# Patch-token transformer layer: pooling, attention and GELU feed-forward on image batches

A Trainium2 kernel in raw Bass, and a series of changes to it. Each change is traced through the code, then its result is given.

The kernel takes 64 images in 16 groups of four and runs four stages of the work in a software pipeline, so that iteration n handles group n in stage 0 and groups n-1 to n-3 in the later stages. SP loads image strips into `xs`; VectorE sums patches, takes the score maxima and forms the attention context; TensorE does all matmuls and transposes into the eight banks of `ps`; ScalarE evacuates `ps` and evaluates `Exp` and the GELU; GPSIMD does the normalisation products and the low-order parts `h_lo` and `w1_lo`. The tables `PE_ORDER`, `ACT_ORDER`, `POOL_ORDER` and `DVE_ORDER` fix at which step of an iteration each engine issues each piece, with 12 slots per iteration on VectorE and 48 steps on the others, and the `*_SETUP` tables place one-time weight preparation among these steps. Every crossing from one engine to another is ordered by a counting semaphore, so a wait must be met by work that is not queued behind it.

## The inputs

The reference program's inputs, by name, type and shape:

~~~text
x: float32 [64, 12, 224, 224]
L0_tok_channel_weights: float32 [12, 192]
L0_attn_W_qkv: float32 [192, 576]
L0_attn_b_qkv: float32 [576]
L0_ffn_w_fc: float32 [768, 192]
L0_ffn_b_fc: float32 [768]
L0_ffn_w_proj: float32 [192, 768]
L0_ffn_b_proj: float32 [192]
L0_ffn_alpha_e: float32 [3]
L0_ffn_alpha_r: float32 [3]
~~~

## The kernel

This version passes the check below. Parts that the changes do not touch are left out, as marked.

~~~python
from contextlib import ExitStack
import numpy as np
import concourse.bass as bass
from concourse import mybir
F32 = mybir.dt.float32
F32R = mybir.dt.float32r
I32 = mybir.dt.int32
ALU = mybir.AluOpType
ACT = mybir.ActivationFunctionType
AX = mybir.AxisListType
IMAGES, CHANNELS, SIDE = 64, 12, 224
PATCH = 16
GRID = SIDE // PATCH
TOKENS = GRID * GRID
EMBED = 192
HIDDEN = 768
EPS = 1e-5
EMBED_CHOICES = (96, 144, 192)
RATIO_CHOICES = (2, 3, 4)
MIXES = len(EMBED_CHOICES) * len(RATIO_CHOICES)
GROUP = 4
GROUPS = IMAGES // GROUP
Q = 32
HALF = TOKENS // 2
PLANES = 16
TILES = GROUP * CHANNELS // PLANES
RUNS, RUN = 4, PATCH // 4
HALF_GRID = GRID // 2
PIECES = ((0, 2), (2, 4), (4, 6), (6, 7))
E2 = EMBED // 2
HT = HIDDEN // 128
PAIR_TOKENS = 2 * TOKENS
ONE_P = CHANNELS
CTX = CHANNELS
ONE_U = 2 * CHANNELS
BASIS = ONE_U + 1
ONE_F = BASIS
MAX_P = Q - 1
COLS = GROUP * CHANNELS
SEL_AT = 128
MASK_G = SEL_AT + TILES * 2 * COLS
MASK_S, ONE_B, LO_ACT, LO_W = MASK_G + 128, MASK_G + 256, MASK_G + 384, MASK_G + 385
QUADRANT = LO_W + 1
FULL = QUADRANT + GROUP
ROW_P, ROW_C, ROW_ONE_U, ROW_ONE_P, ROW_ONE_F, ROW_IN = 0, 128, 256, 384, 512, 640
ROW_OUT = ROW_IN + EMBED
ROW_48 = ROW_OUT + HIDDEN
ROWS = ROW_48 + COLS
PAIR_MASK = TILES * 2 * 128
PAIRED = PAIR_MASK + COLS
SLOTS = len(PIECES) * TILES
STEPS = 4 * SLOTS
LAG = 3
MAGIC = float(0x5F3759DF)
PE_ORDER = {
    "loop": {
        "sum_rows": (31, 47), "turn_phat": 61, "apply_a": 63, "scores": 65, "turn_max": 72, "scores_t": 73, "weigh": 77,
        "turn_context": 79, "turn_u": 82, "apply_g2": 87, "turn_uhat": 116,
        "hidden": (123, 124, 130, 132, 134, 137, 140, 141, 143, 145, 148, 148),
        "project": (139, 142, 147, 148, 148, 152, 153, 154, 154, 156, 157, 159, 161, 163, 165, 166, 168, 169, 170,
            171, 172, 179, 181, 185),
    },
    0: {
        "hidden": (122, 123, 130, 136, 139, 141, 143, 143, 143, 145, 148, 148),
    },
    13: {
        "project": (139, 142, 146, 147, 151, 157, 157, 157, 157, 157, 157, 159, 161, 163, 165, 166, 168, 169, 173,
            175, 178, 182, 183, 183),
    },
    14: {
        "project": (138, 141, 146, 147, 150, 151, 152, 153, 154, 155, 156, 158, 165, 165, 165, 166, 168, 168, 172,
            174, 178, 180, 183, 183),
    },
    15: {
        "hidden": (122, 123, 129, 131, 134, 136, 136, 140, 142, 145, 148, 152),
        "project": (138, 141, 143, 147, 150, 151, 152, 153, 154, 155, 156, 156, 157, 159, 161, 162, 164, 165, 169,
            171, 175, 177, 181, 181),
    },
}
ACT_ORDER = {
    "loop": {
        "copy_p_tok": 48, "copy_phat": 60, "copy_b": 61, "copy_max": 68, "exponentials": 69, "copy_context": 74,
        "copy_u": 79, "copy_uhat": 115, "gelu": (124, 124, 132, 133, 134, 141, 141, 141, 142, 146, 154, 156),
        "take_out": (147, 150, 155, 160, 167, 167, 182, 185),
    },
}
POOL_ORDER = {
    "loop": {
        "p_into_u": 65, "keep_u": (109, 143),
        "low_part": (123, 123, 123, 123, 124, 124, 124, 133, 136, 145, 157, 157),
    },
}
DVE_ORDER = {
    "loop": {
        "maxima": 17, "context": 20, "low_parts": 30,
    },
    0: {
        "low_parts": 31,
    },
    1: {
        "maxima": 18,
    },
}
PE_SETUP = {"basis": (0, 32), "gram": (1, 5), "f": (1, 23), "w1": (1, 38)}
ACT_SETUP = {"basis": (0, 41), "f": (1, 38), "w1": (1, 44)}
DVE_SETUP = {"centre": (0, 0), "gram": (0, 1), "scores": (0, 5), "biases": (0, 9), "basis": (1, 0),
             "g2": (1, 0), "f": (1, 9)}
def constants():
    full = np.zeros((128, FULL), np.float32)
    full[:, :128] = np.eye(128)
    plane, half = np.arange(128) // (2 * RUNS), np.arange(128) // RUNS % 2
    for t in range(TILES):
        for p in range(128):
            full[p, SEL_AT + COLS * (2 * t + half[p]) + PLANES * t + plane[p]] = 1.0
    block = np.kron(np.eye(GROUP), np.ones((Q, Q)))
    full[:, MASK_G:MASK_G + 128] = block / EMBED
    full[:, MASK_S:MASK_S + 128] = block / np.sqrt(EMBED)
    for b in range(GROUP):
        full[Q * b + ONE_P, ONE_B + Q * b + MAX_P] = 1.0
    quadrant = np.arange(128) // Q
    full[:, LO_ACT] = -(quadrant % 2)
    full[:, LO_W] = -(quadrant // 2)
    full[:, QUADRANT:] = np.kron(np.eye(GROUP), np.ones((Q, 1)))
    rows = np.zeros((CHANNELS, ROWS), np.float32)
    for b in range(GROUP):
        for c in range(CHANNELS):
            rows[c, ROW_P + Q * b + c] = 1.0
            rows[c, ROW_C + Q * b + CTX + c] = 1.0
            rows[c, ROW_48 + CHANNELS * b + c] = 1.0
        rows[0, ROW_ONE_U + Q * b + ONE_U] = 1.0
        rows[0, ROW_ONE_P + Q * b + ONE_P] = 1.0
        rows[0, ROW_ONE_F + Q * b + ONE_F] = 1.0
    for i, e in enumerate(EMBED_CHOICES):
        for j, r in enumerate(RATIO_CHOICES):
            k = len(RATIO_CHOICES) * i + j
            rows[k, ROW_IN:ROW_IN + e] = 1.0
            rows[k, ROW_OUT:ROW_OUT + r * e] = 1.0
    paired = np.zeros((COLS, PAIRED), np.float32)
    for t in range(TILES):
        for p in range(128):
            paired[PLANES * t + plane[p], 128 * (2 * t + half[p]) + p] = 1.0
    paired[:, PAIR_MASK:] = np.kron(np.eye(GROUP), np.ones((CHANNELS, CHANNELS))) / EMBED
    return full, rows, paired
def build(nc, x, cw, wqkv, bqkv, wfc, bfc, wproj, bproj, alpha_e, alpha_r, const_full, const_rows, const_paired, out):
    with ExitStack() as ctx:
        def sb(name, shape, dt=F32):
            return ctx.enter_context(nc.sbuf_tensor(name, shape, dt))
        def sem(name):
            return ctx.enter_context(nc.semaphore(name))
        cf = sb("cf", [128, FULL])
        cr = sb("cr", [CHANNELS, ROWS])
        cw_sb = sb("cw_sb", [CHANNELS, EMBED])
# ... lines 153 to 155 left out
        bqkv_sb = sb("bqkv_sb", [1, 3 * EMBED])
        bfc_sb = sb("bfc_sb", [1, HIDDEN])
        wproj_sb = sb("wproj_sb", [E2, 2, HIDDEN])
        bproj_sb = sb("bproj_sb", [1, EMBED])
        alpha_sb = sb("alpha_sb", [MIXES, 2])
# ... lines 161 to 163 left out
        cwt_48 = sb("cwt_48", [E2, 2, COLS])
        gram_48 = sb("gram_48", [COLS, COLS])
        qkt = sb("qkt", [E2, 4, 128])
        basis_mean = sb("basis_mean", [128, 1])
        basis_t = sb("basis_t", [E2, 2, 128])
        sel_gram = sb("sel_gram", [128, TILES, 2, 2, COLS])
        score_mat = sb("score_mat", [128, 128])
        g2 = sb("g2", [128, 128])
        resid = sb("resid", [128, GROUP, EMBED])
        f_stack = sb("f_stack", [128, HIDDEN], F32R)
        w1_hi = sb("w1_hi", [128, HT, EMBED], F32R)
        w1_lo = sb("w1_lo", [128, HT, EMBED], F32R)
        xs = sb("xs", [128, TILES, HALF_GRID, RUN * SIDE])
        pooled = sb("pooled", [128, TILES, HALF])
        p_tok = sb("p_tok", [HALF, 2, GROUP, CHANNELS])
        context_rows = sb("context_rows", [128, TOKENS])
        u_tok = sb("u_tok", [HALF, 2, GROUP, Q])
        phat_tok = sb("phat_tok", [HALF, 2, GROUP, Q])
        uhat_tok = sb("uhat_tok", [HALF, 2, GROUP, 4, Q])
        prod = sb("prod", [HALF, 2, 2, GROUP, BASIS])
        stat = sb("stat", [HALF, 4, 2, 2 * GROUP])
        newton = sb("newton", [HALF, 2, 2 * GROUP])
        phat_rows = sb("phat_rows", [128, TOKENS])
        b_rows = sb("b_rows", [128, TOKENS])
        probs_t = sb("probs_t", [HALF, GROUP, 2, TOKENS])
        three_halves = sb("three_halves", [HALF, 2, 2 * GROUP])
        zero = sb("zero", [128, 1])
        row_inv = sb("row_inv", [HALF, 2, GROUP])
        u_rows = sb("u_rows", [128, TOKENS])
        u_kept = [sb("u_kept0", [128, TOKENS]), sb("u_kept1", [128, TOKENS])]
        uhat_hi = sb("uhat_hi", [128, GROUP * TOKENS], F32R)
        uhat_stack = sb("uhat_stack", [128, GROUP * TOKENS], F32R)
        h_f32 = sb("h_f32", [128, 4, PAIR_TOKENS])
        h_hi = sb("h_hi", [128, 2, HT, PAIR_TOKENS], F32R)
        h_lo = sb("h_lo", [128, 2, HT, PAIR_TOKENS], F32R)
        out_sb = sb("out_sb", [128, 2, GROUP, EMBED])
        coef = probs_t[0:E2].rearrange("p b h k -> p (b h k)")[:, 0:2 * HIDDEN].rearrange("p (k h) -> p k h", k=2)
        w0t = h_f32[0:E2].rearrange("p s c -> p (s c)")[:, 0:2 * HIDDEN].rearrange("p (k h) -> p k h", k=2)
        cwt = prod[0:E2].rearrange("p n h b r -> p (n h b r)")[:, 0:256].rearrange("p (k c) -> p k c", k=2)
        wfc_sb = out_sb[:].rearrange("p h b e -> p (h b) e")[:, 0:HT, :]
        paired_sb = h_f32[0:COLS].rearrange("p s c -> p (s c)")[:, 0:PAIRED]
        w1_f32 = h_f32[:].rearrange("p s c -> p (s c)")[:, 0:HT * EMBED].rearrange("p (t e) -> p t e", t=HT)
        basis_sb, basis_c = out_sb[:, 1, 2, :], out_sb[:, 1, 3, :]
        f_hi = uhat_hi[:, 0:HIDDEN]
        ps = ctx.enter_context(nc.psum_tensor("ps", [128, 8, 512], F32))
        HB, OB = 4, 6
        x_landed = [sem(f"x_landed{slot}") for slot in range(SLOTS)]
        cf_landed = sem("cf_landed")
        cr_landed = sem("cr_landed")
        cw_landed = sem("cw_landed")
        wqkv_landed = sem("wqkv_landed")
        mix_landed = sem("mix_landed")
        wfc_landed = sem("wfc_landed")
        wproj_landed = sem("wproj_landed")
        setup_pe = sem("setup_pe")
        setup_act = sem("setup_act")
        setup_dve = sem("setup_dve")
        setup_pool = sem("setup_pool")
        setup_pool_self = sem("setup_pool_self")
        scored = sem("scored")
        reduced = sem("reduced")
        pool_summed = sem("pool_summed")
        p_tok_ready = sem("p_tok_ready")
        stat_steps = sem("stat_steps")
        newton_steps = sem("newton_steps")
        phat_tok_ready = sem("phat_tok_ready")
        phat_turned = sem("phat_turned")
        phat_rows_ready = sem("phat_rows_ready")
# ... lines 232 to 268 left out
        def first(n):
            return is_step(n, 0)
        def order(table, m):
            return {**table["loop"], **table.get(m, {})} if isinstance(m, int) else table["loop"]
        def is_step(n, k):
            return isinstance(n, int) and n == k
        def run(engine, iteration, start=0):
            for n in range(start, GROUPS + LAG):
                if n == LAG:
                    with engine.Fori(LAG, GROUPS) as i:
                        iteration(i, set(range(LAG + 1)))
                elif n < LAG or n >= GROUPS:
                    iteration(n, {k for k in range(LAG + 1) if 0 <= n - k < GROUPS})
        @block.sync
        def _(sp):
            def load(n, slot):
                t, piece = divmod(slot, len(PIECES))
                for i in range(*PIECES[piece]):
                    sp.dma_start(xs[:, t, i, :],
                                 x_tiles[n, 2 * PLANES * t:2 * PLANES * (t + 1), :, i, :]).then_inc(x_landed[slot], 16)
            def reload(n, slot):
                sp.wait_ge(reduced, SLOTS * (n - 1) + slot + 1)
                load(n, slot)
            def send(m, half):
                sp.wait_ge(out_ready, 8 * m + 4 * half + 4)
                sp.dma_start(out_tiles[2 * m + half],
                             out_sb[0:HALF, half].rearrange("p (b h) e -> p b h e", b=2)).then_inc(out_sent[half], 16)
            def iteration(n, on, loads=True):
                for slot in range(SLOTS):
                    if loads:
                        reload(n + 1, slot)
                    if slot == 4 and 3 in on:
                        send(n - 3, 0)
                    if slot == 10 and 3 in on:
                        send(n - 3, 1)
            sp.dma_start(cr[:], const_rows).then_inc(cr_landed, 16)
            sp.dma_start(cw_sb[:], cw).then_inc(cw_landed, 16)
            sp.dma_start(cf[:], const_full).then_inc(cf_landed, 16)
            sp.dma_start(paired_sb, const_paired).then_inc(cf_landed, 16)
            sp.dma_start(alpha_sb[:, 0:1], alpha_e).then_inc(mix_landed, 16)
# ... lines 309 to 330 left out
        def _(dve):
            def reduce_piece(n, slot):
                t, piece = divmod(slot, len(PIECES))
                low, high = PIECES[piece]
                dve.wait_ge(x_landed[slot], 16 * (high - low) * n + 16 * (high - low))
                if piece == 0 and not first(n):
                    dve.wait_ge(pool_summed, 2 * n - 1 if t < 2 else 2 * n)
                rows = xs[:, t, low:high, :].rearrange("p i (r j k) -> p i j r k", r=RUN, k=PATCH)
                dve.tensor_reduce(pooled[:, t, GRID * low:GRID * high].rearrange("p (i j) -> p i j", j=GRID), rows,
                                  AX.XY, ALU.add).then_inc(reduced, 1)
            def statistics(n, norm1, norm2):
                at = 4 * (n - 1)
# ... lines 343 to 365 left out
                dve.wait_ge(stat_steps, at + 2)
                dve.tensor_scalar(stat[:, 1], stat[:, 0], EPS, None, ALU.add).then_inc(stat_steps, 1)
                dve.wait_ge(stat_steps, at + 3)
                dve.tensor_scalar(stat[:, 3], stat[:, 1], -0.5, None, ALU.mult)
                dve.tensor_scalar(stat[:, 2].bitcast(I32), stat[:, 1].bitcast(I32), -0.5, MAGIC,
                                  ALU.mult, ALU.add).then_inc(stat_steps, 1)
            def maxima(m):
                for b in range(GROUP):
                    dve.wait_ge(scores_ready, 4 * m + b + 1)
                    dve.tensor_reduce(phat_tok[:, :, b, MAX_P],
                                      ps[0:HALF, b, 0:PAIR_TOKENS].rearrange("p (h k) -> p h k", h=2),
                                      AX.X, ALU.max, negate=True).then_inc(max_ready, 1)
            def context(m):
                dve.wait_ge(context_ready, m + 1)
                sums = ps[0:HALF, 1, 256:512].rearrange("p (h b r) -> p h b r", h=2, b=GROUP)
                dve.reciprocal(row_inv[:], sums[:, :, :, ONE_P]).then_inc(row_inv_ready, 1)
                dve.wait_ge(row_inv_ready, m + 1)
                for h in range(2):
                    last = dve.tensor_tensor(u_tok[:, h, :, CTX:ONE_U], sums[:, h, :, 0:CHANNELS],
                                             row_inv[:, h, :].unsqueeze(2).broadcast_to([HALF, GROUP, CHANNELS]),
                                             ALU.mult)
                last.then_inc(u_tok_ready, 1)
            def low_parts(f):
                dve.wait_ge(uhat_hi_ready, f + 1)
                if not first(f):
                    dve.wait_ge(hidden_summed, 12 * f)
                for k in range(2):
                    last = dve.scalar_tensor_tensor(
                        out=uhat_stack[:, PAIR_TOKENS * k:PAIR_TOKENS * (k + 1)],
                        in0=uhat_hi[:, PAIR_TOKENS * k:PAIR_TOKENS * (k + 1)].bitcast(F32),
                        scalar=cf[:, LO_ACT:LO_ACT + 1], in1=ps[:, HB + k, 0:PAIR_TOKENS],
                        op0=ALU.mult, op1=ALU.add)
                last.then_inc(uhat_ready, 1)
            def setup_centre():
                dve.wait_ge(cw_landed, 16)
                dve.tensor_reduce(cw_mean[:], cw_sb[:], AX.X, ALU.add, negate=True).then_inc(setup_dve, 1)
                dve.wait_ge(setup_dve, 1)
                dve.tensor_scalar(cw_mean[:], cw_mean[:], 1.0 / EMBED, None, ALU.mult).then_inc(setup_dve, 1)
                dve.wait_ge(setup_dve, 2)
                dve.tensor_scalar(cwc[:], cw_sb[:], cw_mean[:], None, ALU.add).then_inc(setup_dve, 1)
                dve.wait_ge(mix_landed, 32)
                dve.tensor_tensor(mix[:], alpha_sb[:, 0:1], alpha_sb[:, 1:2], ALU.mult).then_inc(setup_dve, 1)
                dve.wait_ge(setup_dve, 4)
                dve.wait_ge(cr_landed, 16)
                dve.tensor_scalar(mix_in[:], cr[0:MIXES, ROW_IN:ROW_IN + EMBED], mix[:], None,
                                  ALU.mult).then_inc(setup_dve, 1)
            def setup_gram():
                dve.wait_ge(cf_landed, 32)
                dve.tensor_copy(sel_gram[:, :, :, 0, :].rearrange("p t h c -> p (t h) c"),
                                cf[:, SEL_AT:MASK_G].rearrange("p (t c) -> p t c", c=COLS))
                dve.wait_ge(setup_pe, PE_G1)
                dve.tensor_tensor(gram_48[:], ps[0:COLS, 0, 0:COLS], paired_sb[:, PAIR_MASK:],
                                  ALU.mult).then_inc(setup_dve, 1)
            def setup_scores():
                dve.wait_ge(setup_pe, PE_A)
                dve.tensor_tensor(score_mat[:], ps[:, 1, 0:128], cf[:, MASK_S:MASK_S + 128],
                                  ALU.mult).then_inc(scored, 1)
                dve.wait_ge(scored, 1)
                dve.tensor_tensor(score_mat[:], score_mat[:], cf[:, ONE_B:ONE_B + 128], ALU.add).then_inc(setup_dve, 1)
            def setup_biases():
                dve.wait_ge(setup_pe, PE_W0T)
                dve.wait_ge(wfc_landed, 32)
                dve.wait_ge(wproj_landed, 32)
                for k in range(2):
                    dve.tensor_tensor(bfc_sb[0:1, 384 * k:384 * (k + 1)], bfc_sb[0:1, 384 * k:384 * (k + 1)],
                                      ps[0:1, 4 + k, 0:384], ALU.mult)
                dve.tensor_tensor(bproj_sb[:], bproj_sb[:], ps[0:1, 6, 0:EMBED], ALU.mult).then_inc(setup_dve, 1)
            def setup_basis():
                dve.wait_ge(setup_pe, PE_BASIS)
                for b in range(GROUP):
                    dve.tensor_scalar(resid[:, b], ps[:, 3, 256:256 + EMBED], cf[:, QUADRANT + b:QUADRANT + b + 1],
                                      None, ALU.mult)
                dve.tensor_copy(basis_sb, ps[:, 3, 0:EMBED]).then_inc(setup_dve, 1)
                dve.wait_ge(setup_dve, DVE_BASIS)
                dve.tensor_reduce(basis_mean[:], basis_sb, AX.X, ALU.add, negate=True).then_inc(setup_dve, 1)
                dve.wait_ge(setup_dve, 10)
                dve.tensor_scalar(basis_mean[:], basis_mean[:], 1.0 / EMBED, None, ALU.mult).then_inc(setup_dve, 1)
                dve.wait_ge(setup_dve, 11)
                dve.tensor_scalar(basis_c, basis_sb, basis_mean[:], None, ALU.add).then_inc(setup_dve, 1)
            def setup_g2():
                dve.wait_ge(setup_pe, PE_G2)
                dve.tensor_tensor(g2[:], ps[:, 1, 0:128], cf[:, MASK_G:MASK_G + 128], ALU.mult).then_inc(setup_dve, 1)
            def setup_f():
                dve.wait_ge(setup_act, ACT_FHI)
                for k in range(2):
                    last = dve.scalar_tensor_tensor(
                        out=f_stack[:, 384 * k:384 * (k + 1)], in0=f_hi[:, 384 * k:384 * (k + 1)].bitcast(F32),
                        scalar=cf[:, LO_W:LO_W + 1], in1=ps[:, 4 + k, 0:384], op0=ALU.mult, op1=ALU.add)
                last.then_inc(setup_dve, 1)
            SETUP = {"centre": setup_centre, "gram": setup_gram, "scores": setup_scores, "biases": setup_biases,
                     "basis": setup_basis, "g2": setup_g2, "f": setup_f}
            def iteration(n, on):
                for slot in range(SLOTS):
# ... lines 459 to 465 left out
                    for k in sorted(on, reverse=True):
                        m, now = n - k, SLOTS * k + slot
                        at = order(DVE_ORDER, m)
                        if now == at["maxima"]:
                            maxima(m)
                        if now == at["context"]:
                            context(m)
                        if now == at["low_parts"]:
                            low_parts(m)
            run(dve, iteration)
        @block.tensor
        def _(pe):
            def mm(o, a, b, start=True, stop=True):
                return pe.matmul(o, a, b, start=start, stop=stop)
            def setup():
                pe.wait_ge(cr_landed, 16)
                pe.wait_ge(setup_dve, DVE_CWC)
                for k in range(2):
                    mm(ps[0:E2, 2, COLS * k:COLS * (k + 1)], cwc[:, E2 * k:E2 * (k + 1)],
# ... lines 485 to 493 left out
                last.then_inc(setup_pe, 1)
                pe.wait_ge(setup_dve, DVE_GRAM)
                for t in range(2 * TILES):
                    last = mm(ps[:, 1, COLS * t:COLS * (t + 1)], paired_sb[:, 128 * t:128 * (t + 1)], gram_48[:])
# ... lines 498 to 508 left out
                last.then_inc(setup_pe, 1)
                pe.wait_ge(setup_dve, DVE_MIX)
                for k in range(2):
                    for j in range(2):
# ... lines 513 to 528 left out
            def setup_basis():
                pe.wait_ge(setup_act, ACT_W0T)
                pe.wait_ge(setup_dve, DVE_BIAS)
                for at in (0, 256):
                    o = ps[:, 3, at:at + EMBED]
                    mm(o, cr[:, ROW_P:ROW_P + 128], cw_sb[:], True, False)
                    for k in range(2):
                        mm(o, cwt_ctx[:, k, :], wqkv_sb[:, k, 2 * EMBED:3 * EMBED], False, False)
                    last = mm(o, cr[0:1, ROW_ONE_U:ROW_ONE_U + 128], bqkv_sb[0:1, 2 * EMBED:3 * EMBED], False, at == 0)
                    if at:
                        last = mm(o, cr[0:1, ROW_ONE_U:ROW_ONE_U + 128], bproj_sb[0:1, :], False, True)
                last.then_inc(setup_pe, 1)
            def setup_gram():
                pe.wait_ge(setup_dve, DVE_CENTRED)
                for k in range(2):
                    last = pe.transpose(ps[0:E2, 2, 128 * k:128 * (k + 1)], basis_c[:, E2 * k:E2 * (k + 1)], ident)
                last.then_inc(setup_pe, 1)
                pe.wait_ge(setup_act, ACT_BT)
                for k in range(2):
                    last = mm(ps[:, 1, 0:128], basis_t[:, k, :], basis_t[:, k, :], k == 0, k == 1)
                last.then_inc(setup_pe, 1)
            def setup_f():
                pe.wait_ge(setup_pool, POOL_W0T)
                for j in range(2):
                    o = ps[:, 4 + j, 0:384]
                    for k in range(2):
                        mm(o, basis_t[:, k, :], w0t[:, k, 384 * j:384 * (j + 1)], k == 0, False)
                    last = mm(o, cr[0:1, ROW_ONE_F:ROW_ONE_F + 128], bfc_sb[0:1, 384 * j:384 * (j + 1)], False, True)
                last.then_inc(setup_pe, 1)
            def setup_w1():
                pe.wait_ge(setup_pool, POOL_WPROJ)
                pe.wait_ge(setup_dve, DVE_F)
                for t in range(HT):
                    for k in range(2):
                        at = EMBED * (t % 2) + E2 * k
                        last = pe.transpose(ps[:, (4, 6, 7)[t // 2], at:at + E2], wproj_sb[:, k, 128 * t:128 * (t + 1)],
                                            ident[0:E2, 0:E2])
                last.then_inc(setup_pe, 1)
            def sum_rows(n, part):
                o = ps[0:HALF, 0, 0:4 * COLS]
                for t in ((0, 1), (2,))[part]:
                    pe.wait_ge(reduced, SLOTS * n + len(PIECES) * (t + 1))
                    last = mm(o, pooled[:, t, :], sel_gram[:, t].rearrange("p h g c -> p (h g c)"), t == 0, t == 2)
                last.then_inc(pool_summed, 1)
            def turn_phat(m):
                pe.wait_ge(phat_tok_ready, 3 * m + 3)
                for h in range(2):
                    last = pe.transpose(ps[:, 0, HALF * h:HALF * (h + 1)],
                                        phat_tok[:, h].rearrange("p b r -> p (b r)"), ident[0:HALF, 0:HALF])
                last.then_inc(phat_turned, 1)
            def apply_a(m):
                pe.wait_ge(phat_rows_ready, m + 1)
                mm(ps[:, 0, 0:TOKENS], score_mat[:], phat_rows[:]).then_inc(b_summed, 1)
            def scores(m):
                pe.wait_ge(b_rows_ready, m + 1)
                if first(m):
                    pe.wait_ge(setup_dve, DVE_G2)
                for h in range(2):
                    for b in range(GROUP):
                        last = mm(ps[0:HALF, b, TOKENS * h:TOKENS * (h + 1)],
                                  phat_rows[Q * b:Q * (b + 1), HALF * h:HALF * (h + 1)], b_rows[Q * b:Q * (b + 1), :])
                        if h == 1:
                            last.then_inc(scores_ready, 1)
            def turn_max(m):
                pe.wait_ge(max_ready, 4 * m + 4)
                for h in range(2):
                    last = pe.transpose(ps[:, 0, HALF * h:HALF * (h + 1)],
                                        phat_tok[:, h].rearrange("p b r -> p (b r)"), ident[0:HALF, 0:HALF])
                last.then_inc(max_turned, 1)
            def scores_t(m):
                pe.wait_ge(max_rows_ready, m + 1)
                for b in range(GROUP):
                    for k in range(2):
                        last = mm(ps[0:HALF, b, TOKENS * k:TOKENS * (k + 1)],
                                  b_rows[Q * b:Q * (b + 1), HALF * k:HALF * (k + 1)], phat_rows[Q * b:Q * (b + 1), :])
                    last.then_inc(scores_t_ready, 1)
            def weigh(m):
                pe.wait_ge(probs_t_ready, 4 * m + 4)
                for k in range(2):
                    for b in range(GROUP):
                        last = mm(ps[Q * b:Q * (b + 1), 1, 0:TOKENS], phat_tok[:, k, b, :], probs_t[:, b, k, :],
                                  k == 0, k == 1)
                last.then_inc(context_summed, 1)
            def turn_context(m):
                pe.wait_ge(context_rows_ready, m + 1)
                for h in range(2):
                    last = pe.transpose(ps[0:HALF, 1, 256 + 128 * h:256 + 128 * (h + 1)],
                                        context_rows[:, HALF * h:HALF * (h + 1)], ident)
                last.then_inc(context_ready, 1)
            def turn_u(m):
                pe.wait_ge(u_tok_ready, m + 1)
                pe.wait_ge(p_in_u_ready, m + 1)
                for h in range(2):
                    last = pe.transpose(ps[:, 2, HALF * h:HALF * (h + 1)],
                                        u_tok[:, h].rearrange("p b r -> p (b r)"), ident[0:HALF, 0:HALF])
                last.then_inc(u_turned, 1)
            def apply_g2(m):
                pe.wait_ge(u_rows_ready, m + 1)
                for h in range(2):
                    last = mm(ps[0:HALF, 1, 128 * h:128 * (h + 1)], u_rows[:, HALF * h:HALF * (h + 1)], g2[:])
                last.then_inc(g2_summed, 1)
            def turn_uhat(m):
                pe.wait_ge(uhat_tok_ready, 2 * m + 2)
                if first(m):
# ... lines 633 to 642 left out
            def hidden(f, unit):
                if unit == 0:
                    pe.wait_ge(uhat_ready, f + 1)
                if not (first(f) and unit < 2):
                    pe.wait_ge(gelu_done, 12 * f + unit - 1)
                half, t = divmod(unit, HT)
                mm(ps[:, HB + unit % 2, 0:PAIR_TOKENS], f_stack[:, 128 * t:128 * (t + 1)],
                   uhat_stack[:, PAIR_TOKENS * half:PAIR_TOKENS * (half + 1)]).then_inc(hidden_summed, 1)
            def project(f, part):
                half = part // 12
                if first(f) and part == 0:
# ... lines 654 to 671 left out
            SETUP = {"basis": setup_basis, "gram": setup_gram, "f": setup_f, "w1": setup_w1}
# ... lines 673 to 713 left out
        def _(act):
            def setup():
# ... lines 716 to 725 left out
                act.copy(coef[:, :, 0:384], ps[0:E2, 2:4, 0:384])
                act.copy(coef[:, :, 384:768], ps[0:E2, 6:8, 0:384]).then_inc(setup_act, 1)
                act.wait_ge(setup_pe, PE_W0T)
                act.copy(w0t[:, :, 0:512], ps[0:E2, 2:4, :])
                act.copy(w0t[:, :, 512:768],
                         ps[0:E2, 7, :].rearrange("p (k c) -> p k c", k=2)).then_inc(setup_act, 1)
            def setup_basis():
                act.wait_ge(setup_pe, PE_BT)
                act.copy(basis_t[:], ps[0:E2, 2, 0:256].rearrange("p (k c) -> p k c", k=2)).then_inc(setup_act, 1)
            def setup_f():
                act.wait_ge(setup_pe, PE_F)
                act.copy(f_hi.rearrange("p (k c) -> p k c", k=2), ps[:, 4:6, 0:384]).then_inc(setup_act, 1)
            def setup_w1():
                act.wait_ge(setup_pe, PE_W1)
                act.copy(w1_f32[:, 0:2, :], ps[:, 4, 0:384].rearrange("p (t e) -> p t e", t=2))
                act.copy(w1_f32[:, 2:6, :].rearrange("p (a t) e -> p a (t e)", a=2), ps[:, 6:8, 0:384])
                act.copy(w1_hi[:, 0:2, :], ps[:, 4, 0:384].rearrange("p (t e) -> p t e", t=2))
                act.copy(w1_hi[:, 2:6, :].rearrange("p (a t) e -> p a (t e)", a=2),
                         ps[:, 6:8, 0:384]).then_inc(setup_act, 1)
            def copy_p_tok(m):
                act.wait_ge(pool_summed, 2 * m + 2)
                if not first(m):
                    act.wait_ge(p_in_u_ready, m)
                sums = ps[0:HALF, 0, 0:4 * COLS].rearrange("p (h g c) -> p h g c", h=2, g=2)
                act.copy(p_tok[:].rearrange("p h b r -> p h (b r)"), sums[:, :, 0, :]).then_inc(p_tok_ready, 1)
            def copy_phat(m):
                act.wait_ge(phat_turned, m + 1)
                act.copy(phat_rows[:], ps[:, 0, 0:TOKENS]).then_inc(phat_rows_ready, 1)
            def copy_b(m):
                act.wait_ge(b_summed, m + 1)
                act.copy(b_rows[:], ps[:, 0, 0:TOKENS]).then_inc(b_rows_ready, 1)
            def copy_max(m):
                act.wait_ge(max_turned, m + 1)
                act.copy(phat_rows[:], ps[:, 0, 0:TOKENS]).then_inc(max_rows_ready, 1)
            def exponentials(m):
                for b in range(GROUP):
                    act.wait_ge(scores_t_ready, 4 * m + b + 1)
                    act.activation(probs_t[:, b].rearrange("p k q -> p (k q)"), ps[0:HALF, b, 0:PAIR_TOKENS],
                                   ACT.Exp).then_inc(probs_t_ready, 1)
            def copy_context(m):
                act.wait_ge(context_summed, m + 1)
                act.copy(context_rows[:], ps[:, 1, 0:TOKENS]).then_inc(context_rows_ready, 1)
            def copy_u(m):
                act.wait_ge(u_turned, m + 1)
                if not first(m):
                    act.wait_ge(u_kept_ready[0], m)
                act.copy(u_rows[:], ps[:, 2, 0:TOKENS]).then_inc(u_rows_ready, 1)
            def copy_uhat(m):
                act.wait_ge(uhat_turned, m + 1)
                act.copy(uhat_hi[:].rearrange("p (k c) -> p k c", k=2),
                         ps[:, HB:HB + 2, 0:PAIR_TOKENS]).then_inc(uhat_hi_ready, 1)
            def gelu(f, unit):
                half, t = divmod(unit, HT)
                if not (first(f) and unit < 4):
                    act.wait_ge(h_lo_ready, 12 * f + unit - 3)
                if t == 0 and not first(f):
                    act.wait_ge(out_summed, 8 * f - 4 + 4 * half)
                act.wait_ge(hidden_summed, 12 * f + unit + 1)
                summed = ps[:, HB + unit % 2, 0:PAIR_TOKENS]
                act.activation(h_f32[:, unit % 4, :], summed, ACT.Gelu_apprx_tanh)
                act.activation(h_hi[:, half, t, :], summed, ACT.Gelu_apprx_tanh).then_inc(gelu_done, 1)
            def take_out(f, unit):
                half, tile = divmod(unit, 4)
                act.wait_ge(out_summed, 8 * f + 4 * half + tile + 1)
                if tile == 0 and not first(f):
                    act.wait_ge(out_sent[half], 16 * f)
                act.copy(out_sb[0:HALF, half, tile, :], ps[0:HALF, OB + tile % 2, 0:EMBED]).then_inc(out_ready, 1)
            SETUP = {"basis": setup_basis, "f": setup_f, "w1": setup_w1}
# ... lines 794 to 826 left out
        def _(pool):
            def setup():
# ... lines 829 to 832 left out
                pool.wait_ge(setup_pool_self, 4)
                pool.memset(phat_tok[:, :, :, ONE_P:ONE_P + 1], 1.0).then_inc(setup_pool_self, 1)
                pool.memset(u_tok[:, :, :, ONE_U:ONE_U + 1], 1.0).then_inc(setup_pool_self, 1)
                pool.memset(uhat_tok[:, :, :, :, ONE_F:ONE_F + 1].rearrange("p h b c r -> p (h b) c r"),
# ... lines 837 to 840 left out
                pool.wait_ge(setup_act, ACT_W0T)
                pool.tensor_tensor(w0t, w0t, coef, ALU.mult).then_inc(setup_pool, 1)
                pool.wait_ge(wproj_landed, 32)
                pool.tensor_tensor(wproj_sb[:], wproj_sb[:], coef, ALU.mult).then_inc(setup_pool, 1)
            def setup_w1():
                pool.wait_ge(setup_act, ACT_W1)
                pool.tensor_tensor(w1_lo[:], w1_f32, w1_hi[:].bitcast(F32), ALU.subtract).then_inc(setup_pool, 1)
            inv_std = stat[:, 2].rearrange("p k (h b) -> p k h b", h=2)
            def inverse_roots(n):
# ... lines 850 to 852 left out
                for step in range(3):
                    pool.tensor_tensor(newton[:], y, y, ALU.mult).then_inc(newton_steps, 1)
                    pool.wait_ge(newton_steps, at + 4 * step + 1)
                    pool.tensor_tensor(newton[:], newton[:], h, ALU.mult).then_inc(newton_steps, 1)
                    pool.wait_ge(newton_steps, at + 4 * step + 2)
                    pool.tensor_tensor(newton[:], newton[:], three_halves[:], ALU.add).then_inc(newton_steps, 1)
                    pool.wait_ge(newton_steps, at + 4 * step + 3)
                    pool.tensor_tensor(y, y, newton[:], ALU.mult).then_inc(newton_steps, 1)
                    pool.wait_ge(newton_steps, at + 4 * step + 4)
            def scale_p(m):
                if not first(m):
                    pool.wait_ge(context_summed, m)
                for h in range(2):
                    pool.tensor_tensor(phat_tok[:, h, :, 0:CHANNELS], p_tok[:, h],
                                       inv_std[:, 0, h, :].unsqueeze(2).broadcast_to([HALF, GROUP, CHANNELS]),
                                       ALU.mult).then_inc(phat_tok_ready, 1)
                pool.memset(phat_tok[:, :, :, MAX_P:MAX_P + 1], 0.0).then_inc(phat_tok_ready, 1)
            def scale_u():
                shape = [HALF, GROUP, 4, BASIS]
                for h in range(2):
                    pool.tensor_tensor(uhat_tok[:, h, :, :, 0:BASIS],
                                       u_tok[:, h, :, 0:BASIS].unsqueeze(2).broadcast_to(shape),
                                       inv_std[:, 1, h, :].unsqueeze(2).unsqueeze(3).broadcast_to(shape),
                                       ALU.mult).then_inc(uhat_tok_ready, 1)
            def low_part(f, unit):
                half, t = divmod(unit, HT)
                pool.wait_ge(gelu_done, 12 * f + unit + 1)
                pool.tensor_tensor(h_lo[:, half, t, :], h_f32[:, unit % 4, :], h_hi[:, half, t, :].bitcast(F32),
                                   ALU.subtract).then_inc(h_lo_ready, 1)
            def p_columns(a):
                return a[:, :, :, 0:CHANNELS].rearrange("p h b r -> p (h b) r")
            zeros = zero[0:HALF, :].unsqueeze(2).broadcast_to([HALF, 2 * GROUP, CHANNELS])
            def p_into_u(m):
                if not first(m):
                    pool.wait_ge(uhat_tok_ready, 2 * m)
                pool.tensor_tensor(p_columns(u_tok), p_tok[:].rearrange("p h b r -> p (h b) r"), zeros,
                                   ALU.add).then_inc(p_in_u_ready, 1)
            def keep_u(f, half):
                if half == 0:
                    pool.wait_ge(u_rows_ready, f + 1)
                else:
                    pool.wait_ge(u_kept_ready[0], f + 1)
                if not first(f):
                    pool.wait_ge(out_summed, 8 * f - 4 + 4 * half)
                    if half == 0:
                        pool.wait_ge(u_kept_ready[1], f)
                pool.tensor_tensor(u_kept[half][:], (u_rows, u_kept[0])[half][:],
                                   zero[:].broadcast_to([128, TOKENS]), ALU.add).then_inc(u_kept_ready[half], 1)
            def iteration(n, on):
                for step in range(STEPS):
# ... lines 903 to 924 left out
def kernel(x, L0_tok_channel_weights, L0_attn_W_qkv, L0_attn_b_qkv, L0_ffn_w_fc, L0_ffn_b_fc, L0_ffn_w_proj,
# ... lines 926 to 929 left out
    arrays = {
# ... lines 931 to 934 left out
        "alpha_r": np.tile(L0_ffn_alpha_r, len(EMBED_CHOICES)).reshape(-1, 1),
# ... lines 936 to 939 left out
    args = [nc.dram_tensor(k, v.shape, F32, kind="ExternalInput").ap() for k, v in arrays.items()]
    out = nc.dram_tensor("out", (IMAGES, TOKENS, EMBED), F32, kind="ExternalOutput").ap()
# ... lines 942 to 945 left out
~~~

## The check

Each version is built for the chip and then run in the instruction-level simulator with its race detector on. The run must end, and the outputs must be finite and agree with the reference within bounds. A version can fail by a data race (a PSUM bank conflict among them), a semaphore race, a deadlock, NaN or inf, wrong values, a read of memory that it has not written, or a refusal by the build. The simulator fills memory that was never written with NaN and refuses most reads of bytes that still belong to an earlier tile.

## Change 1, to the kernel above

~~~diff
--- before.py
+++ after.py
@@ -54,11 +54,11 @@
 MAGIC = float(0x5F3759DF)
 PE_ORDER = {
     "loop": {
-        "sum_rows": (31, 47), "turn_phat": 61, "apply_a": 63, "scores": 65, "turn_max": 72, "scores_t": 73, "weigh": 77,
-        "turn_context": 79, "turn_u": 82, "apply_g2": 87, "turn_uhat": 116,
+        "sum_rows": (31, 47), "turn_phat": 61, "apply_a": 63, "scores": 65, "turn_max": 70, "scores_t": 72, "weigh": 75,
+        "turn_context": 78, "turn_u": 81, "apply_g2": 86, "turn_uhat": 116,
         "hidden": (123, 124, 130, 132, 134, 137, 140, 141, 143, 145, 148, 148),
-        "project": (139, 142, 147, 148, 148, 152, 153, 154, 154, 156, 157, 159, 161, 163, 165, 166, 168, 169, 170,
-            171, 172, 179, 181, 185),
+        "project": (139, 142, 147, 148, 148, 152, 153, 154, 154, 156, 157, 159, 161, 163, 165, 166, 168, 169, 173,
+            175, 177, 180, 182, 185),
     },
     0: {
         "hidden": (122, 123, 130, 136, 139, 141, 143, 143, 143, 145, 148, 148),
@@ -92,7 +92,7 @@
 }
 DVE_ORDER = {
     "loop": {
-        "maxima": 17, "context": 20, "low_parts": 30,
+        "maxima": 17, "context": 19, "low_parts": 30,
     },
     0: {
         "low_parts": 31,
@@ -104,7 +104,7 @@
 PE_SETUP = {"basis": (0, 32), "gram": (1, 5), "f": (1, 23), "w1": (1, 38)}
 ACT_SETUP = {"basis": (0, 41), "f": (1, 38), "w1": (1, 44)}
 DVE_SETUP = {"centre": (0, 0), "gram": (0, 1), "scores": (0, 5), "biases": (0, 9), "basis": (1, 0),
-             "g2": (1, 0), "f": (1, 9)}
+             "g2": (1, 0), "f": (1, 8)}
 def constants():
     full = np.zeros((128, FULL), np.float32)
     full[:, :128] = np.eye(128)
@@ -185,6 +185,8 @@
         newton = sb("newton", [HALF, 2, 2 * GROUP])
         phat_rows = sb("phat_rows", [128, TOKENS])
         b_rows = sb("b_rows", [128, TOKENS])
+        neg_max = sb("neg_max", [HALF, GROUP, 2])
+        probs = sb("probs", [HALF, GROUP, 2, TOKENS])
         probs_t = sb("probs_t", [HALF, GROUP, 2, TOKENS])
         three_halves = sb("three_halves", [HALF, 2, 2 * GROUP])
         zero = sb("zero", [128, 1])
@@ -197,7 +199,7 @@
         h_hi = sb("h_hi", [128, 2, HT, PAIR_TOKENS], F32R)
         h_lo = sb("h_lo", [128, 2, HT, PAIR_TOKENS], F32R)
         out_sb = sb("out_sb", [128, 2, GROUP, EMBED])
-        coef = probs_t[0:E2].rearrange("p b h k -> p (b h k)")[:, 0:2 * HIDDEN].rearrange("p (k h) -> p k h", k=2)
+        coef = probs[0:E2].rearrange("p b h k -> p (b h k)")[:, 0:2 * HIDDEN].rearrange("p (k h) -> p k h", k=2)
         w0t = h_f32[0:E2].rearrange("p s c -> p (s c)")[:, 0:2 * HIDDEN].rearrange("p (k h) -> p k h", k=2)
         cwt = prod[0:E2].rearrange("p n h b r -> p (n h b r)")[:, 0:256].rearrange("p (k c) -> p k c", k=2)
         wfc_sb = out_sb[:].rearrange("p h b e -> p (h b) e")[:, 0:HT, :]
~~~

The change moves several loop steps in `PE_ORDER`, moves `context` and setup `f` one slot earlier on DVE, and adds buffers `neg_max` and `probs`, with `coef` now viewing `probs`. Two things are to be checked: whether every wait in `context` and `setup_f` can be met by work that does not sit behind it in another queue, and whether `neg_max` and `probs` fit in SBUF beside the other buffers.

With 12 slots per iteration, `"context": 19` puts `context(0)` at slot 7 of iteration 1. It waits for `turn_context(0)`, tensor step 78 - 48 = 30, whose chain starts at `turn_max(0)`, step 22, fed by `maxima(0)` in slot 5. In iteration 2, `hidden(0, 0)` at step 122 - 96 = 26 precedes `turn_context(1)` and needs `low_parts(0)`. That shares slot 7 with `context(1)`, and `sorted(on, reverse=True)` issues it first.

`setup_f`, in slot 8, needs ScalarE step 38, behind `copy_u(0)` at step 31. That copy needs `turn_u(0)`, hence `u_tok_ready` from `context(0)` one slot earlier, and `sum_rows(1, 0)`, whose `reduced` count of 20 ends with slot 7. Every producer is ahead.

`neg_max` and `probs` add 6,304 bytes per partition. The other printed tensors take 197,504. `wqkv_sb`, `cwt_ctx`, `cwc`, `mix_in`, `cw_mean` and `mix`, sized by their uses, take 7,176. The sum, 210,984, is below the about 208 KiB that the Trainium skill's SBUF page gives as usable.

Verdict: it passes the check.

Result: the version passed the check.

## Change 2, on top of change 1

~~~diff
--- before.py
+++ after.py
@@ -185,8 +185,6 @@
         newton = sb("newton", [HALF, 2, 2 * GROUP])
         phat_rows = sb("phat_rows", [128, TOKENS])
         b_rows = sb("b_rows", [128, TOKENS])
-        neg_max = sb("neg_max", [HALF, GROUP, 2])
-        probs = sb("probs", [HALF, GROUP, 2, TOKENS])
         probs_t = sb("probs_t", [HALF, GROUP, 2, TOKENS])
         three_halves = sb("three_halves", [HALF, 2, 2 * GROUP])
         zero = sb("zero", [128, 1])
@@ -199,7 +197,7 @@
         h_hi = sb("h_hi", [128, 2, HT, PAIR_TOKENS], F32R)
         h_lo = sb("h_lo", [128, 2, HT, PAIR_TOKENS], F32R)
         out_sb = sb("out_sb", [128, 2, GROUP, EMBED])
-        coef = probs[0:E2].rearrange("p b h k -> p (b h k)")[:, 0:2 * HIDDEN].rearrange("p (k h) -> p k h", k=2)
+        coef = probs_t[0:E2].rearrange("p b h k -> p (b h k)")[:, 0:2 * HIDDEN].rearrange("p (k h) -> p k h", k=2)
         w0t = h_f32[0:E2].rearrange("p s c -> p (s c)")[:, 0:2 * HIDDEN].rearrange("p (k h) -> p k h", k=2)
         cwt = prod[0:E2].rearrange("p n h b r -> p (n h b r)")[:, 0:256].rearrange("p (k c) -> p k c", k=2)
         wfc_sb = out_sb[:].rearrange("p h b e -> p (h b) e")[:, 0:HT, :]
~~~

The change removes the buffers `neg_max` and `probs` and makes `coef` a view of `probs_t` again, leaving the step tables as they are. Two things are to be checked: whether no remaining line refers to `neg_max` or `probs`, and whether the GPSIMD setup's last read of `coef` is ordered before the first write of `probs_t` by `exponentials`.

In the version it starts from, `neg_max` is named only in its declaration, and `probs` only in its declaration and in the `coef` view. The diff removes both declarations and rewrites the view, so no use is left. `coef` takes columns 0 to 1,535 of the 1,568 in `probs_t`, on 96 of its 98 partitions, so the view is in range.

The last read of `coef` is the GPSIMD product into `wproj_sb`, in `setup`, ahead of `scale_p(0)` on that queue. `exponentials(0)` waits for `scores_t_ready`. `scores_t(0)` waits for `max_rows_ready`, and the chain runs back through `copy_max`, `turn_max`, `maxima`, `scores`, `copy_b`, `apply_a` and `copy_phat` to `turn_phat(0)`, which waits for `phat_tok_ready` of 3. All three increments come from `scale_p(0)`.

The Trainium skill's GPSIMD page says that a core starts its share of the next instruction only after finishing its share of the one before, and that an instruction completes when all eight cores are done. So the third increment implies that `coef` has been read before `probs_t` is written.

Verdict: it passes the check.

Result: the version passed the check.

## Change 3, to the kernel above

~~~diff
--- before.py
+++ after.py
@@ -419,9 +419,7 @@
             def setup_scores():
                 dve.wait_ge(setup_pe, PE_A)
                 dve.tensor_tensor(score_mat[:], ps[:, 1, 0:128], cf[:, MASK_S:MASK_S + 128],
-                                  ALU.mult).then_inc(scored, 1)
-                dve.wait_ge(scored, 1)
-                dve.tensor_tensor(score_mat[:], score_mat[:], cf[:, ONE_B:ONE_B + 128], ALU.add).then_inc(setup_dve, 1)
+                                  ALU.mult).then_inc(setup_dve, 1)
             def setup_biases():
                 dve.wait_ge(setup_pe, PE_W0T)
                 dve.wait_ge(wfc_landed, 32)
@@ -571,7 +569,7 @@
                     last = mm(o, pooled[:, t, :], sel_gram[:, t].rearrange("p h g c -> p (h g c)"), t == 0, t == 2)
                 last.then_inc(pool_summed, 1)
             def turn_phat(m):
-                pe.wait_ge(phat_tok_ready, 3 * m + 3)
+                pe.wait_ge(phat_tok_ready, 2 * m + 2)
                 for h in range(2):
                     last = pe.transpose(ps[:, 0, HALF * h:HALF * (h + 1)],
                                         phat_tok[:, h].rearrange("p b r -> p (b r)"), ident[0:HALF, 0:HALF])
~~~

The change removes the `ONE_B` addition from `setup_scores`, moves the `setup_dve` increment to the remaining multiply, and makes `turn_phat` wait for `2 * m + 2` on `phat_tok_ready`. Two things are to be checked: whether that wait covers every write `scale_p(m)` makes to `phat_tok`, and whether `exponentials` gives finite, correct weights from a `score_mat` without the `ONE_B` term.

`scale_p(m)` writes `phat_tok` three times: one `tensor_tensor` for each of two halves, then a `memset` of column `MAX_P`. Each carries `.then_inc(phat_tok_ready, 1)`, so group 0 brings the count to 3. `turn_phat(0)` now waits for 2 * 0 + 2 = 2, which the two multiplies already give. It transposes `phat_tok[:, h].rearrange("p b r -> p (b r)")`, all 32 columns of each image, column 31 included. That wait is the only one in `turn_phat`, so TensorE reads the `MAX_P` columns with nothing ordering it after the GPSIMD `memset`.

For group 1 the wait of 4 is met by the first of increments 4 to 6, so the channel columns of half 1 are uncovered as well, and a chip could read stale values there.

`ONE_B` put a one at (`ONE_P`, `MAX_P`) of each block of `score_mat`, which made `scores_t` add the negated maximum. Without it `exponentials` takes unshifted scores; the division by the row sum in `context` cancels a shift, so what is left is a risk of overflow in `Exp`. `exponentials(0)` depends, through `copy_phat`, on `turn_phat(0)`, so the data race on `phat_tok` is met first.

Verdict: it fails with a data race.

Result: the version failed with a data race.

~~~text
RaceCondition: Single-core race (core 0)
READ(phat_tok) without proper synchronization with prior op WRITE(phat_tok) which is Pool instruction #31, but this READ is only synchronized with Pool instructions through #30.
Prior Instruction I-2456 :  PL Memset out=[dt.float32@phat_tok_set+31:[[256, 98], [32, 8]]] mode=Const constant=0  update:S[phat_tok_ready]++1
Current Instruction I-772 :  PE Matmult wait:S[phat_tok_ready]>=2 out=[dt.float32@ps_set:[[4096, 128], [1, 98]]] in=[dt.float32@cf_set:[[806, 98], [1, 98]], dt.float32@phat_tok_set:[[256, 98], [1, 128]]] start_tensor_calc=True stop_tensor_calc=True is_transpose=True tile_size=(128, 128) tile_position=(0, 0) 
~~~
